# A change to a kernel

A Trainium2 kernel in raw Bass. Each change is traced through the code before it is run; then its result is given, and at the end why.

## The inputs

From the reference program:

~~~python
kernel_name = 'mk_prb_d1_jaxref_r4_9e46e3'
_drawn_inputs = setup_inputs
def setup_inputs(seed: int=0):
    np.random.seed(seed)
    _w = jnp.asarray
    def _L0_attn_setup():
        import jax, jax.numpy as jnp
        import numpy as np
        B, T, D, H = (2, 512, 256, 16)
        key = jax.random.key(seed)
        k0, k1, k2, k3 = jax.random.split(key, 4)
        s = 0.02
        return {'x': jax.random.normal(k0, (B, T, D), dtype=jnp.float32), 'Wqkv': jax.random.normal(k1, (3 * D, D), dtype=jnp.float32) * s, 'Wout': jax.random.normal(k2, (D, D), dtype=jnp.float32) * s, 'bout': jax.random.normal(k3, (D,), dtype=jnp.float32) * s}
    _L0_attn_in = _L0_attn_setup()
    def _L0_ffn_setup():
        import jax, jax.numpy as jnp
        import numpy as np
        BLOCK = 16
        _GRID = jnp.array([0.0, 0.5, 1.0, 1.5, 2.0, 3.0, 4.0, 6.0], dtype=jnp.float32)
        _MID = jnp.array([0.25, 0.75, 1.25, 1.75, 2.5, 3.5, 5.0], dtype=jnp.float32)
        def fp4_quant_dequant(x):
            shape = x.shape
            xb = x.reshape(shape[:-1] + (shape[-1] // BLOCK, BLOCK))
            scale = jnp.max(jnp.abs(xb), axis=-1, keepdims=True) / 6.0
            scale = jnp.maximum(scale, jnp.float32(1e-12))
            xn = xb / scale
            idx = jnp.searchsorted(_MID, jnp.abs(xn))
            q = _GRID[idx] * jnp.sign(xn) * scale
            return q.reshape(shape)
        def fp4_linear(x, w):
            xq = fp4_quant_dequant(x)
            wq = fp4_quant_dequant(w)
            return jnp.einsum('bsk,nk->bsn', xq, wq)
        key = jax.random.key(seed)
        k1, k2, k3, k4 = jax.random.split(key, 4)
        H, I = (256, 704)
        x = jax.random.normal(k1, (4, 1024, H), dtype=jnp.float32)
        w_gate = jax.random.normal(k2, (I, H), dtype=jnp.float32) * 0.02
        w_up = jax.random.normal(k3, (I, H), dtype=jnp.float32) * 0.02
        w_down = jax.random.normal(k4, (H, I), dtype=jnp.float32) * 0.02
        return {'x': x, 'w_gate': w_gate, 'w_up': w_up, 'w_down': w_down}
    _L0_ffn_in = _L0_ffn_setup()
    _d = {'L0_attn_x': _L0_attn_in['x'], 'L0_attn_Wqkv': _L0_attn_in['Wqkv'], 'L0_attn_Wout': _L0_attn_in['Wout'], 'L0_attn_bout': _L0_attn_in['bout'], 'L0_ffn_w_gate': _L0_ffn_in['w_gate'], 'L0_ffn_w_up': _L0_ffn_in['w_up'], 'L0_ffn_w_down': _L0_ffn_in['w_down']}
    _x0 = _d['L0_attn_x']
    _d['L0_attn_x'] = jax.random.normal(jax.random.fold_in(jax.random.key(seed), 1), (4, 2048, 256), dtype=_x0.dtype)
    del _x0
    return _d
def setup_inputs(seed=0):
    import zlib
    import numpy as np
    out = dict(_drawn_inputs(seed))
    spreads = {}
    factors = {'L0_attn_Wqkv': 8.0,
     'L0_attn_Wout': 8.0,
     'L0_attn_bout': 62.08,
     'L0_ffn_w_gate': 8.0,
     'L0_ffn_w_up': 8.0,
     'L0_ffn_w_down': 8.0}
    for name, (base, spread) in spreads.items():
        noise = np.random.default_rng([zlib.crc32(name.encode()), seed]).standard_normal(out[name].shape)
        drawn = base * np.exp(spread * noise) if base else spread * noise
        out[name] = jnp.asarray(drawn.astype(out[name].dtype))
    for name, factor in factors.items():
        out[name] = (out[name] * factor).astype(out[name].dtype)
    return out
~~~

## The kernel

This version passes the check below. Parts that the changes do not touch are left out, as marked.

~~~python
import struct
from contextlib import ExitStack
import concourse.bass as bass
from concourse import mybir
F32 = mybir.dt.float32
F32R = mybir.dt.float32r
BF16 = mybir.dt.bfloat16
F16 = mybir.dt.float16
I32 = mybir.dt.int32
ALU = mybir.AluOpType
ACT = mybir.ActivationFunctionType
AX_X = mybir.AxisListType.X
P = 128
B, T, D = 4, 2048, 256
H = 16
DH = D // H
I = 704
NTOK = B * T
KD = D // P
# ... lines 20 to 29 left out
HG = 4
NHG = H // HG
SLOT = 32
QC = 512
NQC = T // QC
NKB = T // P
PARTS = 2
SHIFT_PARTS = 2
ROWS = P // 2
STACK_AT = DH
UNIT = 2.0 ** 15
# ... lines 41 to 43 left out
GRP = 512
GT = GRP // P
ICH = I // 2
NCB = ICH // QBLK
PRIMED = 1
def prime(nc, semaphores):
    block = nc.Block()
# ... lines 51 to 72 left out
    def __init__(self, eng, sem, base, total):
        self.eng, self.sem, self.base, self.total, self.n = eng, sem, base, total, 0
# ... lines 75 to 90 left out
class GatedWeights:
    def __init__(self, nc, ctx, once, wts):
        def sb(name, shape, dt=F32):
            return ctx.enter_context(nc.sbuf_tensor(name, shape, dt))
# ... lines 95 to 100 left out
        self.cleared, self.ld = once("w_cleared"), [once(f"w_ld{k}") for k in range(3)]
# ... lines 102 to 111 left out
        for pair in range(ITILES // 2):
# ... lines 113 to 115 left out
    def clear(self, pool):
        pool.memset(self.w[0][:, 5 * D:], 0.0).then_inc(self.cleared, 1)
        pool.memset(self.w[1][:, 5 * D:], 0.0).then_inc(self.cleared, 1)
        pool.memset(self.w[2][:, :], 0.0).then_inc(self.cleared, 1)
    def load(self, sp, sources):
        full = (I // P) * P
        for k in range(2):
            sp.wait_ge(self.cleared, k + 1)
            sp.dma_start(self.w[k][:, 0:5 * D].rearrange("p (o k) -> p o k", k=D),
                         sources[k][0:full, :].rearrange("(o p) k -> p o k", p=P)).then_inc(self.ld[k], 16)
            sp.dma_start(self.w[k][0:I - full, 5 * D:], sources[k][full:I, :]).then_inc(self.ld[k], 16)
        sp.wait_ge(self.cleared, 3)
        sp.dma_start(self.w[2][:, :].rearrange("p (o n) -> p o n", o=KD)[:, :, 0:I],
                     sources[2].rearrange("(o p) n -> p o n", p=P)).then_inc(self.ld[2], 16)
# ... lines 130 to 164 left out
    def fill(self, pe, f, bank, banks, ident):
        k, sources, _, _ = self.fills[f]
        pe.wait_ge(self.quantised, k + 1)
        if f >= banks:
            pe.wait_ge(self.lo_made, f - banks + 1)
        for n, src in enumerate(sources):
            last = pe.transpose(bank[:, n * P:(n + 1) * P], src, ident[:, :])
        last.then_inc(self.filled, 1)
    def high(self, act, f, bank):
        _, _, hi, _ = self.fills[f]
        act.wait_ge(self.filled, f + 1)
        act.activation(hi, as_filled(bank, hi), ACT.Copy).then_inc(self.hi_made, 1)
    def low(self, dve, f, bank):
# ... lines 178 to 184 stand in the diff
        qkv_in = sb("qkv_in", [P, 3 * KD, D])
        out_in = sb("out_in", [P, KD, D])
        ones, spread = sb("w_ones", [P, P]), sb("w_spread", [P, 2, P])
        qk_amax, qk_floor, qk_scale = sb("w_qk_amax", [P, 2]), sb("w_qk_floor", [P, 2]), sb("w_qk_scale", [P, 2])
        banks = [ctx.enter_context(nc.psum_tensor(f"w_bank{i}", [P, 512], F32)) for i in range(4)]
        amax_bank = ctx.enter_context(nc.psum_tensor("w_amax_bank", [P, 512], F32))
# ... lines 191 to 197 left out
        block = ctx.enter_context(nc.Block())
        @block.gpsimd
        def _(pool):
            pool.memset(ident[:, :], 0.0).then_inc(identity_made, 1)
            pool.memset(ones[:, :], 1.0).then_inc(ones_made, 1)
            pool.wait_ge(identity_made, 1)
# ... lines 204 to 209 stand in the diff
            for o in range(KD):
                for hg in range(NHG):
# ... lines 212 to 235 left out
        def _(dve):
# ... lines 237 to 262 left out
            for f, (_, hi, lo, _, _) in enumerate(fills):
                if lo is not None:
                    dve.wait_ge(hi_made, f + 1)
# ... lines 266 to 272 stand in the diff
        def sb(name, shape, dt=F32):
            return ctx.enter_context(nc.sbuf_tensor(name, shape, dt))
        def two(name, shape, dt=F32):
            return [sb(f"{name}{p}", shape, dt) for p in range(2)]
        def sems(name):
            return [sem(f"{name}{p}") for p in range(2)]
# ... lines 279 to 282 left out
        var_eps = two("a_var_eps", [P, GT])
        xt_hi = two("a_xt_hi", [P, KD, GRP], F32R)
        xt_lo = two("a_xt_lo", [P, KD, GRP], F32R)
# ... lines 286 to 291 stand in the diff
        spare = [XT[:, kk, :] for kk in range(KD)] + [QK[:, o, :] for o in range(4)]
        consts = once("a_consts")
        x_ld, var_ready, rstd_ready, xn_ready, norm_st = (
            [once(f"a_x_ld{p}") for p in range(2)], sems("a_var_ready"), sems("a_rstd_ready"), sems("a_xn_ready"), sems("a_norm_st"))
        xt_ps, xt_hi_done, xt_lo_done = sems("a_xt_ps"), sems("a_xt_hi_done"), sems("a_xt_lo_done")
        qk_ps = [sems(f"a_qk_ps{h}_") for h in range(2)]
# ... lines 298 to 303 stand in the diff
        def over_groups(body):
            for g in range(groups):
                body(g // 2, g % 2, lambda k: g + k < groups)
        def later(r, p, k):
            return r + (p + k) // 2, (p + k) % 2
        prime(nc, primed)
        block = ctx.enter_context(nc.Block())
        @block.gpsimd
        def _(pool):
# ... lines 313 to 316 left out
            def make_rstd(r, p):
                pool.wait_ge(var_ready[p], r + 1 + PRIMED)
                pool.tensor_tensor(mean_rstd[p][:, :, 1], var_eps[p][:, :], minus_half[:, :], ALU.pow).then_inc(rstd_ready[p], 1)
            pool.memset(minus_half[:, :], -0.5).then_inc(consts, 1)
            pool.wait_ge(consts, 1)
            load_x(0, 0)
            load_x(0, 1)
# ... lines 324 to 340 stand in the diff
                ch = Chain(dve, dve_own, (r * 2 + p) * own + PRIMED, own)
                dve.wait_ge(x_ld[p], r * 16 + 16)
                for k in range(GT):
                    ins = dve.bn_stats(stats[p][:, k, :], x_in[p][:, k, :])
# ... lines 345 to 396 left out
        def _(pe):
            def turn(r, p):
# ... lines 399 to 401 left out
                for kk in range(KD):
                    for k in range(GT):
                        ins = pe.transpose(XT[:, kk, k * P:(k + 1) * P], xn[p][:, k, kk * P:(kk + 1) * P], ident[:, :])
                ins.then_inc(xt_ps[p], 1)
            turn(0, 0)
            def body(r, p, ahead):
                before = later(r, p, -1)
# ... lines 409 to 414 stand in the diff
                        for n, (w, m, kk) in enumerate(terms):
                            ins = pe.matmul(QK[:, o, :], w[:, kk, o * P:(o + 1) * P], m[:, kk, :],
                                            start=n == 0, stop=n == len(terms) - 1)
                    ins.then_inc(qk_ps[h][p], 1)
# ... lines 419 to 427 left out
                ins.then_inc(v_ps[p], 1)
            over_groups(body)
            last = later(0, 0, groups - 1)
# ... lines 431 to 436 stand in the diff
            def turned_high(r, p):
                act.wait_ge(xt_ps[p], r + 1 + PRIMED)
                act.activation(xt_hi[p][:, :, :], XT[:, :, :], ACT.Copy).then_inc(xt_hi_done[p], 1)
            act.wait_ge(consts, 1)
            turned_high(0, 0)
            def body(r, p, ahead):
                act.wait_ge(parts_st[p], r * (16 * 2 * PARTS) + PRIMED)
                for h in range(2):
                    s = slice(2 * h, 2 * h + 2)
                    act.wait_ge(qk_ps[h][p], r + 1 + PRIMED)
# ... lines 447 to 452 stand in the diff
            over_groups(body)
            for f in range(len(gated_w.fills)):
                gated_w.high(act, f, spare[f % len(spare)])
        @block.sync
        def _(sp):
            def store_norm(r, p):
# ... lines 459 to 464 stand in the diff
                g = r * 2 + p
                tokens = bass.ds(g * GRP, GRP)
                for k, done in enumerate((part0_done, part1_done)):
                    for h, name in enumerate(("q", "k")):
# ... lines 469 to 471 left out
                        sp.dma_start(dram[name][k, :, tokens].rearrange("(o p) t -> p o t", p=P),
                                     part[k][p][:, s, :]).then_inc(parts_st[p], 16)
                    if k == 1 and ahead(2):
                        store_norm(*later(r, p, 2))
# ... lines 476 to 487 stand in the diff
    for at, k in enumerate(order):
        eng.dma_start(dst[at * DH:(at + 1) * DH, :, :],
                      src[k, bass.ds(h * DH, heads * DH), tokens].rearrange("(h d) t -> d h t", d=DH)).then_inc(sem, 16)
def load_pairs(eng, dst, src, order, hg, tokens, sem):
    for e in range(2):
        for n, k in enumerate(order):
            at = e * ROWS + STACK_AT + n * DH
            eng.dma_start(dst[at:at + DH, :, :],
# ... lines 496 to 518 stand in the diff
            return ctx.enter_context(nc.sbuf_tensor(name, shape, dt))
        self.row_turned, self.minus_max = sb("m_row_turned", [P, P]), sb("m_minus_max", [P, P])
        self.minus_unit = sb("m_minus_unit", [P, 1])
        self.part = [sb(f"m_part{k}", [P, P], F16) for k in range(SHIFT_PARTS)]
        self.turned, self.negated = once("m_turned"), once("m_negated")
        self.part0, self.part1, self.st = once("m_part0"), once("m_part1"), once("m_st")
        self.primed = [self.turned, self.negated, self.part0, self.part1]
        self.dmas = SHIFT_PARTS * (P // SLOT)
# ... lines 527 to 534 left out
    def store(self, pool, n, dram):
        pool.wait_ge(self.part1, n + 1 + PRIMED)
        for k in range(SHIFT_PARTS):
            rows = dram["shift"][k, bass.ds(n * MAX_HEADS, MAX_HEADS), :].rearrange("h (i t) -> (h i) t", t=P)
            for a in range(P // SLOT):
                at = slice(a * SLOT, (a + 1) * SLOT)
                pool.dma_start(rows[:, at].rearrange("(c r) s -> r c s", r=SLOT),
                               self.part[k][at, :].rearrange("r (c s) -> r c s", s=SLOT)).then_inc(self.st, 16)
    def stored(self, eng, n):
        eng.wait_ge(self.st, 16 * self.dmas * (n + 1))
class Ahead:
    def __init__(self, nc, ctx, once, dram, x_rows, bout, last_shift):
        self.dram, self.x_rows, self.bout, self.last_shift = dram, x_rows, bout, last_shift
        self.primed = []
        def sem(name):
            self.primed.append(once(name))
            return self.primed[-1]
        def sems(name):
            return [sem(f"{name}{p}") for p in range(2)]
        def sb(name, shape, dt=F32):
            return ctx.enter_context(nc.sbuf_tensor(name, shape, dt))
        def two(name, shape, dt=F32):
            return [sb(f"{name}{p}", shape, dt) for p in range(2)]
        self.q_st, self.k_st = two("q_st", [P, HG // 2, QC], F16), two("k_st", [P, HG // 2, T], F16)
        self.quarter, self.future = sb("quarter", [P, SLOT], BF16), sb("future", [P, P], BF16)
        self.v_in, self.v_sb = sb("v_in", [P, NKB, D]), two("v_sb", [P, NKB, HG * SLOT])
        self.x_in, self.bias, self.norm = sb("x_in", [P, XRING, D]), sb("bias", [P, D]), sb("norm", [P, ALL, 2])
        self.consts, self.q_zeroed, self.bias_ld, self.norm_ld = once("consts"), once("q_zeroed"), once("bias_ld"), once("norm_ld")
        self.v_slots, self.k_units = once("v_slots"), [once(f"k_units{p}") for p in range(2)]
        self.group_ld, self.q_ld, self.v_ld, self.v_ready = sems("group_ld"), sems("q_ld"), sem("v_ld"), sem("v_ready")
# ... lines 565 to 614 left out
    def load_first(self, sp):
        sp.dma_start(self.norm[:, :, :], self.dram["norm"]).then_inc(self.norm_ld, 16)
        sp.dma_start(self.bias[:, :], self.bout.rearrange("(a n) -> a n", a=1).to_broadcast([P, D])).then_inc(self.bias_ld, 16)
        self.load_keys(sp, 0)
        sp.wait_ge(self.q_zeroed, 4)
        self.load_queries(sp, 0)
# ... lines 621 to 786 stand in the diff
        self.group = b * NHG + hg
        self.chunk = self.group * NQC + c
        self.diagonal = j >= c * (QC // P)
        self.skip = max(0, j * P - c * QC)
        self.width = QC - self.skip
        self.first, self.last = j == 0, (j + 1) * P == (c + 1) * QC
        self.early, self.late = [], []
TILES = T // P
ALL = B * TILES
MARKS = 40
STEP_COST = -85
# ... lines 798 to 808 left out
    ends, total = [], 0
# ... lines 810 to 812 left out
    at = 0
# ... lines 814 to 823 left out
DOWN_AT = (38, 4)
# ... lines 825 to 834 left out
def projected_at(t, side):
    g = t - PROJ_FROM
# ... lines 837 to 843 stand in the diff
    fb = D // QBLK
    hb = I // QBLK
    inside = sum(projected_at(t, side) is not None for t in range(ALL) for side in range(2))
    primed = []
    sem = loop_sems(primed)
    with ExitStack() as ctx:
        def sb(name, shape, dt=F32):
            return ctx.enter_context(nc.sbuf_tensor(name, shape, dt))
        def two(name, shape, dt=F32):
            return [sb(f"{name}{p}", shape, dt) for p in range(2)]
        def ps(name, shape):
            return ctx.enter_context(nc.psum_tensor(name, shape, F32))
        def sems(name):
            return [sem(f"{name}{p}") for p in range(2)]
        q_st, k_st, quarter, future, v_in, v_sb = ahead.q_st, ahead.k_st, ahead.quarter, ahead.future, ahead.v_in, ahead.v_sb
        probs = [[sb(f"probs{h}_{n}", [P, 2, QC]) for n in range(PROBS)] for h in range(2)]
        o_turned = two("o_turned", [P, QC])
# ... lines 861 to 872 stand in the diff
        xt_hi, xt_lo = sb("xt_hi", [P, KD * P], F32R), sb("xt_lo", [P, KD * P], F32R)
        gate_sb, below = two("gate_sb", [P, ICH]), two("below", [P, ICH])
# ... lines 875 to 879 left out
        consts, bias_ld, norm_ld = ahead.consts, ahead.bias_ld, ahead.norm_ld
        group_ld, q_ld, v_ld, v_ready, x_ld = ahead.group_ld, ahead.q_ld, ahead.v_ld, ahead.v_ready, ahead.x_ld
        scored, exped = sems("scored"), sems("exped")
# ... lines 883 to 892 left out
        dve_own, aside = sem("dve_own"), once("aside")
# ... lines 894 to 899 left out
        block = ctx.enter_context(nc.Block())
# ... lines 901 to 906 left out
            def store(m, tiles):
                sp.wait_ge(y_final, m + tiles + PRIMED)
                b, at = divmod(m, TILES)
                sp.dma_start(out_rows[bass.ds(m * P, tiles * P), :].rearrange("(k p) d -> p k d", p=P),
                             y[:, at:at + tiles, :]).then_inc(y_st, 16)
# ... lines 912 to 1316 left out
def bass_attention_beside_fp4_gated_layer(nc, x, Wqkv, Wout, bout, w_gate, w_up, w_down, out):
    x_rows = x.rearrange("b t d -> (b t) d")
    out_rows = out.rearrange("b t d -> (b t) d")
    dram = {
# ... lines 1321 to 1326 stand in the diff
    with ExitStack() as ctx:
        def sem(name):
            return ctx.enter_context(nc.semaphore(name))
        def loop_sems(primed):
# ... lines 1331 to 1334 left out
        def sb(name, shape, dt=F32):
            return ctx.enter_context(nc.sbuf_tensor(name, shape, dt))
        ident, exp_scale = sb("ident", [P, P]), sb("exp_scale", [P, 1])
        wts = {"out": sb("w_out", [P, NHG // 2, D])}
        for half in ("hi", "lo"):
# ... lines 1340 to 1355 stand in the diff
    import numpy as _np
    import concourse.bacc as _bacc
# ... lines 1358 to 1361 left out
    for name in _INS:
        a = _np.ascontiguousarray(inputs[name])
        arrays[f"in_{name}_dram"] = a
        args.append(nc.dram_tensor(f"in_{name}_dram", a.shape, _mybir.dt.from_np(a.dtype), kind="ExternalInput").ap())
    for i, (shape, dtype) in enumerate(_OUTS):
        dt = _mybir.dt.from_np(_np.dtype(dtype))
        args.append(nc.dram_tensor(f"out_{i}_dram", shape, dt, kind="ExternalOutput").ap())
# ... lines 1369 to 1372 left out
~~~

## The check

Each version is built for the chip and then run in the instruction-level simulator with its race detector on. The run must end, and the outputs must be finite and agree with the reference within bounds. A version can fail by a data race, a semaphore race, a deadlock, NaN or inf, wrong values, a read of memory that it has not written, or a refusal by the build. The simulator fills memory that was never written with NaN and refuses most reads of bytes that still belong to an earlier tile.

## Change 1, to the kernel above

~~~diff
--- before.py
+++ after.py
@@ -178,7 +178,7 @@
         _, _, hi, lo = self.fills[f]
         dve.wait_ge(self.hi_made, f + 1)
         dve.tensor_tensor(lo, as_filled(bank, hi), hi.bitcast(F32), ALU.subtract).then_inc(self.lo_made, 1)
-def weights_phase(nc, sem, wts, gated_w, ident, exp_scale, Wqkv, Wout, sources):
+def weights_phase(nc, sem, wts, gated_w, stacks, ident, exp_scale, Wqkv, Wout, sources):
     with ExitStack() as ctx:
         def sb(name, shape, dt=F32):
             return ctx.enter_context(nc.sbuf_tensor(name, shape, dt))
@@ -204,6 +204,7 @@
             pool.affine_select(out=ident[:, :], in_=ident[:, :], compare_op=ALU.not_equal, fill=1.0, base=0,
                                pattern=[[-1, P]], channel_multiplier=1).then_inc(identity_made, 1)
             gated_w.clear(pool)
+            stacks.clear(pool, 0)
         @block.sync
         def _(sp):
             sp.dma_start(qkv_in[:, :, :], Wqkv.rearrange("(o p) k -> p o k", p=P)).then_inc(qkv_ld, 16)
@@ -266,7 +267,8 @@
                     dve.tensor_tensor(lo, as_filled(banks[f][:, :], hi), hi.bitcast(F32), ALU.subtract)
             ch.close()
 SCALES_IN, STEPS_IN, ADD_IN, TAKE_IN = (0, 1, 5), (2, 6, 9), (3, 7, 10), (4, 8, 11)
-def projection_phase(nc, once, loop_sems, wts, gated_w, ident, x_rows, dram):
+FIRST_LOADS_IN = (7, 9)
+def projection_phase(nc, once, loop_sems, wts, gated_w, ident, x_rows, dram, stacks):
     primed = []
     sem = loop_sems(primed)
     with ExitStack() as ctx:
@@ -286,6 +288,8 @@
         part = [two(f"a_part{k}_", [P, 4, GRP], F16) for k in range(PARTS)]
         v_out = two("a_v", [P, GT, D])
         minus_half = sb("a_minus_half", [P, GT])
+        k_whole, k_diff = two("a_k", [P, 2, GRP]), sb("a_k_diff", [P, 2, GRP // 2])
+        diff_part = [two(f"a_k_diff_part{k}_", [P, 2, GRP // 2], F16) for k in range(PARTS)]
         XT = ctx.enter_context(nc.psum_tensor("a_XT", [P, KD, GRP], F32))
         QK = ctx.enter_context(nc.psum_tensor("a_QK", [P, 4, GRP], F32))
         V = ctx.enter_context(nc.psum_tensor("a_V", [P, GT, D], F32))
@@ -298,6 +302,8 @@
         part0_done = [sems(f"a_part0_done{h}_") for h in range(2)]
         part1_done = [sems(f"a_part1_done{h}_") for h in range(2)]
         parts_st, v_ps, v_done, v_st = sems("a_parts_st"), sems("a_v_ps"), sems("a_v_done"), sems("a_v_st")
+        k_copied, k_differenced, diff_st = sems("a_k_copied"), sems("a_k_differenced"), sems("a_diff_st")
+        diff_part0, diff_part1 = sems("a_diff_part0_"), sems("a_diff_part1_")
         dve_own, aside = sem("a_dve_own"), once("a_aside")
         own = 2
         groups = NTOK // GRP
@@ -324,17 +330,35 @@
             make_rstd(0, 0)
             make_rstd(0, 1)
             load_x(1, 0)
+            stacks.clear(pool, 1)
+            stacks.masks(pool, ident)
+            def key_differences(r, p):
+                blocks = k_whole[p][:, :, :].rearrange("p o (n e k) -> p (o n) e k", e=2, k=PAIR)
+                before = later(r, p, -1)
+                pool.wait_ge(k_copied[p], r + 1 + PRIMED)
+                pool.wait_ge(diff_part1[before[1]], before[0] + 1 + PRIMED)
+                pool.tensor_tensor(k_diff[:, :, :].rearrange("p o (n k) -> p (o n) k", k=PAIR), blocks[:, :, 1, :],
+                                   blocks[:, :, 0, :], ALU.subtract).then_inc(k_differenced[p], 1)
+                pool.wait_ge(k_differenced[p], r + 1 + PRIMED)
+                pool.wait_ge(diff_st[p], r * (16 * PARTS) + PRIMED)
+                pool.tensor_copy(diff_part[0][p][:, :, :], k_diff[:, :, :]).then_inc(diff_part0[p], 1)
+                pool.wait_ge(diff_part0[p], r + 1 + PRIMED)
+                pool.tensor_tensor(diff_part[1][p][:, :, :], k_diff[:, :, :], diff_part[0][p][:, :, :], ALU.subtract) \
+                    .then_inc(diff_part1[p], 1)
             def body(r, p, ahead):
                 if ahead(2):
                     make_rstd(*later(r, p, 2))
                 if ahead(3):
                     load_x(*later(r, p, 3))
                 g = 2 * r + p
+                if g:
+                    key_differences(*later(r, p, -1))
                 if g in TAKE_IN:
                     gated_w.rescale(pool, TAKE_IN.index(g))
                 if g in SCALES_IN:
                     gated_w.normalise(pool, SCALES_IN.index(g))
             over_groups(body)
+            key_differences(*later(0, 0, groups - 1))
         @block.vector
         def _(dve):
             def statistics(r, p):
@@ -409,6 +433,8 @@
                 pe.wait_ge(xt_lo_done[p], r + 1 + PRIMED)
                 for h in range(2):
                     pe.wait_ge(part1_done[h][before[1]], before[0] + 1 + PRIMED)
+                    if h == 1:
+                        pe.wait_ge(k_copied[before[1]], before[0] + 1 + PRIMED)
                     for o in (2 * h, 2 * h + 1):
                         terms = [(w, m, kk) for kk in range(KD) for w, m in
                                  ((wts["qkv_hi"], xt_hi[p]), (wts["qkv_hi"], xt_lo[p]), (wts["qkv_lo"], xt_hi[p]))]
@@ -431,6 +457,8 @@
             for f in range(len(gated_w.fills)):
                 if f in (KD, KD + 2):
                     pe.wait_ge(part1_done[(f - KD) // 2][last[1]], last[0] + 1 + PRIMED)
+                if f == KD + 2:
+                    pe.wait_ge(k_copied[last[1]], last[0] + 1 + PRIMED)
                 gated_w.fill(pe, f, spare[f % len(spare)], len(spare), ident)
         @block.scalar
         def _(act):
@@ -447,6 +475,8 @@
                     act.activation(part[0][p][:, s, :], QK[:, s, :], ACT.Copy).then_inc(part0_done[h][p], 1)
                 if ahead(1):
                     turned_high(*later(r, p, 1))
+                act.wait_ge(k_differenced[p], r + PRIMED)
+                act.activation(k_whole[p][:, :, :], QK[:, 2:4, :], ACT.Copy).then_inc(k_copied[p], 1)
                 act.wait_ge(v_ps[p], r + 1 + PRIMED)
                 act.wait_ge(v_st[p], r * 16 + PRIMED)
                 act.activation(v_out[p][:, :, :], V[:, :, :], ACT.Copy).then_inc(v_done[p], 1)
@@ -459,6 +489,11 @@
                 sp.wait_ge(consts, 1)
                 sp.wait_ge(rstd_ready[p], r + 1 + PRIMED)
                 sp.dma_start(dram["norm"][:, bass.ds((r * 2 + p) * GT, GT), :], mean_rstd[p][:, :, :]).then_inc(norm_st[p], 16)
+            def store_differences(r, p):
+                for k, done in enumerate((diff_part0, diff_part1)):
+                    sp.wait_ge(done[p], r + 1 + PRIMED)
+                    sp.dma_start(dram["kd"][k, :, bass.ds((r * 2 + p) * GRP // 2, GRP // 2)].rearrange("(o p) t -> p o t", p=P),
+                                 diff_part[k][p][:, :, :]).then_inc(diff_st[p], 16)
             store_norm(0, 0)
             store_norm(0, 1)
             def body(r, p, ahead):
@@ -476,12 +511,21 @@
                 sp.wait_ge(consts, 1)
                 sp.wait_ge(v_done[p], r + 1 + PRIMED)
                 sp.dma_start(dram["v"][:, bass.ds(g * GT, GT), :], v_out[p][:, :, :]).then_inc(v_st[p], 16)
+                if g:
+                    store_differences(*later(r, p, -1))
+                if g in FIRST_LOADS_IN:
+                    for half in range(2):
+                        sp.wait_ge(parts_st[half], T // GRP // 2 * (16 * 2 * PARTS) + PRIMED)
+                        sp.wait_ge(diff_st[half], T // GRP // 2 * (16 * PARTS) + PRIMED)
+                    stacks.load(sp, 0, FIRST_LOADS_IN.index(g), dram)
             over_groups(body)
+            store_differences(*later(0, 0, groups - 1))
             for p in range(2):
                 rounds = groups // 2
                 sp.wait_ge(norm_st[p], 16 * rounds + PRIMED)
                 sp.wait_ge(parts_st[p], 16 * 2 * PARTS * rounds + PRIMED)
                 sp.wait_ge(v_st[p], 16 * rounds + PRIMED)
+                sp.wait_ge(diff_st[p], 16 * PARTS * rounds + PRIMED)
 Q_STACK, K_STACK = (0, 1, 0), (0, 0, 1)
 STACK_DMAS = 2 * len(Q_STACK)
 def load_stack(eng, dst, src, order, h, heads, tokens, sem):
@@ -496,23 +540,63 @@
                           src[k, hg * HG * DH:(hg + 1) * HG * DH, tokens].rearrange("(p e d) t -> e d p t", e=2, d=DH)[e]) \
                 .then_inc(sem, 16)
 PAIR = P // 2
-MAX_Q, MAX_K = Q_STACK, K_STACK
-MAX_ROWS = 3 * DH
-MAX_SECOND = P // 2
 MAX_LOAD = 2
-MAX_KEYS = 1024
-MAX_BUFS = 4
-MAX_EXCESS = 8
-MAX_LEAD = 2
+MAX_COLS = T // 2
+MAX_HALF = MAX_COLS // 2
+MAX_EXCESS = 6
+MAX_LEAD = 1
 MAX_HEADS = 8
+class MaxUnit:
+    def __init__(self, block, buf, at):
+        self.block, self.buf, self.at = block, buf, at
+        self.cols = (block + 1) * PAIR
+        self.banks = [(buf, b) for b in range(at // MAX_HALF, (at + self.cols - 1) // MAX_HALF + 1)]
+        self.cuts = [(c, min(self.cols, c + MAX_HALF)) for c in range(0, self.cols, MAX_HALF)]
 def max_units():
     units = []
-    for i in range(NKB):
-        for k0 in range(0, (i + 1) * P, MAX_KEYS):
-            units.append((i, k0, min(MAX_KEYS, (i + 1) * P - k0), k0 > 0))
-    units.sort(key=lambda unit: -unit[2])
-    half = len(units) // 2
-    return [unit for pair in zip(units[:half], units[:half - 1:-1]) for unit in pair]
+    wide = [(i, NKB + NKB // 2 - 1 - i) for i in range(NKB - 1, NKB - NKB // 4 - 1, -1)]
+    narrow = [(i, NKB // 2 - 1 - i) for i in range(NKB // 2 - 1, NKB // 4 - 1, -1)]
+    for n, pair in enumerate(wide):
+        units += [MaxUnit(i, buf, 0) for buf, i in enumerate(pair)]
+        if n % 2 == 0:
+            units += [MaxUnit(i, buf, at) for buf in range(2) for at, i in zip((0, MAX_HALF), narrow[n + buf])]
+    return units
+class MaxStacks:
+    def __init__(self, once, shared):
+        self.shared = shared
+        self.q, self.k = ([tile[:, p * T:(p + 1) * T].bitcast(F16).rearrange("p (h t) -> p h t", h=MAX_LOAD) for p in range(2)]
+                          for tile in shared)
+        self.cleared, self.ld = once("m_cleared"), [once(f"m_stack_ld{p}") for p in range(2)]
+        self.dmas = 2 * (len(Q_STACK) + len(K_STACK))
+    def allocate(self, nc, ctx, once):
+        self.masked, self.future = (ctx.enter_context(nc.sbuf_tensor("m_masked", [P, P], BF16)),
+                                    ctx.enter_context(nc.sbuf_tensor("m_future", [P, PAIR], BF16)))
+        self.consts = once("m_consts")
+    def clear(self, pool, which):
+        for e in range(2):
+            pool.memset(self.shared[which][e * ROWS + SLOT:(e + 1) * ROWS, :], 0.0).then_inc(self.cleared, 1)
+    def masks(self, pool, ident):
+        pool.memset(self.future[:, :], 0.0).then_inc(self.consts, 1)
+        pool.tensor_copy(self.masked[:, :], ident[:, :]).then_inc(self.consts, 1)
+        pool.wait_ge(self.consts, 2)
+        for e in range(2):
+            rows = slice(e * PAIR, (e + 1) * PAIR)
+            pool.affine_select(out=self.future[rows, :], in_=self.future[rows, :], compare_op=ALU.is_ge, fill=-1e30, base=0,
+                               pattern=[[-1, PAIR]], channel_multiplier=1).then_inc(self.consts, 1)
+        pool.affine_select(out=self.masked[PAIR:P, 0:PAIR], in_=self.masked[PAIR:P, 0:PAIR], compare_op=ALU.is_ge, fill=1.0,
+                           base=PAIR - 2, pattern=[[0, PAIR]], channel_multiplier=-1).then_inc(self.consts, 1)
+        pool.affine_select(out=self.masked[PAIR:P, PAIR:P], in_=self.masked[PAIR:P, PAIR:P], compare_op=ALU.is_ge, fill=0.0,
+                           base=PAIR - 2, pattern=[[0, PAIR]], channel_multiplier=-1).then_inc(self.consts, 1)
+        pool.wait_ge(self.consts, 6)
+        pool.affine_select(out=self.future[PAIR:P, :], in_=self.future[PAIR:P, :], compare_op=ALU.is_ge, fill=-1e30, base=PAIR - 2,
+                           pattern=[[0, PAIR]], channel_multiplier=-1).then_inc(self.consts, 1)
+    def load(self, sp, b, load, dram):
+        p, head = load % 2, load * MAX_LOAD
+        sp.wait_ge(self.cleared, 4)
+        load_stack(sp, self.q[p], dram["q"], Q_STACK, head, MAX_LOAD, bass.ds(b * T, T), self.ld[p])
+        load_stack(sp, self.k[p], dram["k"], K_STACK, head, MAX_LOAD, bass.ds(b * T, T), self.ld[p])
+        load_stack(sp, self.q[p][ROWS:P, :, :], dram["q"], Q_STACK, head, MAX_LOAD, bass.ds(b * T, T), self.ld[p])
+        load_stack(sp, self.k[p][ROWS:P, :, 0:T // 2], dram["kd"], K_STACK, head, MAX_LOAD, bass.ds(b * T // 2, T // 2), self.ld[p])
 class LastShift:
     def __init__(self, nc, ctx, once):
         def sb(name, shape, dt=F32):
@@ -621,166 +705,126 @@
         self.load_values(sp, 0)
         self.load_tile(sp, 0)
         self.load_tile(sp, 1)
-def shift_phase(nc, once, loop_sems, ident, dram, ahead, last_shift):
+def shift_phase(nc, once, loop_sems, dram, ahead, last_shift, stacks, ident):
     units = max_units()
-    assert len(units) % MAX_EXCESS == 0 and MAX_HEADS * NKB == P
-    split = MAX_KEYS // P
+    assert sorted(unit.block for unit in units) == list(range(NKB)) and MAX_HEADS * NKB == P
     primed = []
     sem = loop_sems(primed)
     with ExitStack() as ctx:
         def sb(name, shape, dt=F32):
             return ctx.enter_context(nc.sbuf_tensor(name, shape, dt))
-        def two(name, shape, dt=F32):
-            return [sb(f"{name}{p}", shape, dt) for p in range(2)]
-        def sems(name, n=2):
-            return [sem(f"{name}{p}") for p in range(n)]
-        q_diff, q_st, k_st = (two("m_q_diff", [P, MAX_LOAD, T], F16), two("m_q", [P, MAX_LOAD, T], F16),
-                              two("m_k", [P, MAX_LOAD, T], F16))
-        excess = [sb(f"m_excess{u}", [P, MAX_KEYS // 2]) for u in range(MAX_EXCESS)]
-        row_max, second_max = sb("m_row_max", [P, MAX_HEADS, NKB]), sb("m_second_max", [P, MAX_HEADS, NKB - split])
+        q_st, k_st, masked, future = stacks.q, stacks.k, stacks.masked, stacks.future
+        excess = [sb(f"m_excess{u}", [P, MAX_COLS]) for u in range(MAX_EXCESS)]
+        row_max = sb("m_row_max", [P, MAX_HEADS, NKB])
         row_turned = last_shift.row_turned
-        ident_bf, future, zero = sb("m_ident", [P, P], BF16), sb("m_future", [P, P], BF16), sb("m_zero", [P, 1], F16)
-        S = [ctx.enter_context(nc.psum_tensor(f"m_S{u}", [P, MAX_KEYS // 2], F32)) for u in range(MAX_BUFS)]
-        DIFF = [ctx.enter_context(nc.psum_tensor(f"m_DIFF{u}", [P, MAX_KEYS // 2], F32)) for u in range(MAX_BUFS)]
-        consts, zeroed, stack_ld, stack_free = once("m_consts"), [once(f"m_zeroed{p}") for p in range(2)], sems("m_stack_ld"), sems("m_stack_free")
-        q_ld, q_negated = sems("m_q_ld"), sems("m_q_negated")
-        differed, exceeded = sems("m_differed", MAX_BUFS), sems("m_exceeded", MAX_BUFS)
-        scored, reduced = sems("m_scored", MAX_BUFS), sems("m_reduced", MAX_EXCESS)
-        joined, turned, negated = sem("m_joined"), last_shift.turned, last_shift.negated
-        aside = once("m_aside")
+        S = [ctx.enter_context(nc.psum_tensor(f"m_S{u}", [P, MAX_COLS], F32)) for u in range(2)]
+        DIFF = [ctx.enter_context(nc.psum_tensor(f"m_DIFF{u}", [P, MAX_COLS], F32)) for u in range(2)]
+        stack_free = [sem(f"m_stack_free{p}") for p in range(2)]
+        differed, exceeded, scored, reduced = sem("m_differed"), sem("m_exceeded"), sem("m_scored"), sem("m_reduced")
+        turned, negated = last_shift.turned, last_shift.negated
+        unit_made, aside = once("m_unit_made"), once("m_aside")
         rounds = H // MAX_HEADS
         loads = MAX_HEADS // MAX_LOAD
         per_load = MAX_LOAD * len(units)
-        load_dmas = len(MAX_Q) + 2 * len(MAX_K)
         prime(nc, primed + ahead.primed + last_shift.primed)
         block = ctx.enter_context(nc.Block())
         def loads_before(n, load):
             return n * (loads // 2) + load // 2
-        round_units = [(h, *unit) for h in range(MAX_HEADS) for unit in units]
-        def uses(n, u, bufs):
-            return n * (len(round_units) // bufs) + u // bufs + 1
+        round_units = [(h, unit) for h in range(MAX_HEADS) for unit in units]
+        total = B * rounds * len(round_units)
+        def before(n, u):
+            return n * len(round_units) + u
+        def holders(n, u):
+            banks = set(round_units[u][1].banks)
+            for back in range(1, len(units)):
+                if before(n, u) >= back and banks & set(round_units[u - back][1].banks):
+                    return before(n, u) - back + 1
+            return 0
         @block.gpsimd
         def _(pool):
-            rows = slice(MAX_SECOND, MAX_SECOND + MAX_ROWS)
-            pool.memset(ident_bf[:, :], 0.0).then_inc(consts, 1)
-            pool.memset(future[:, :], 0.0).then_inc(consts, 1)
-            pool.memset(zero[:, :], 0.0).then_inc(consts, 1)
-            pool.memset(last_shift.minus_unit[:, :], -1.0 / UNIT).then_inc(consts, 1)
-            pool.wait_ge(consts, 4)
-            pool.affine_select(out=ident_bf[:, :], in_=ident_bf[:, :], compare_op=ALU.not_equal, fill=1.0, base=0,
-                               pattern=[[-1, P]], channel_multiplier=1).then_inc(consts, 1)
-            pool.affine_select(out=future[:, :], in_=future[:, :], compare_op=ALU.is_ge, fill=-1e30, base=0,
-                               pattern=[[-1, P]], channel_multiplier=1).then_inc(consts, 1)
-            def negate(n, load):
-                p = load % 2
-                pool.wait_ge(q_ld[p], loads_before(n, load) * (16 * len(MAX_Q)) + 16 * len(MAX_Q) + PRIMED)
-                pool.wait_ge(stack_free[p], loads_before(n, load) + PRIMED)
-                pool.tensor_tensor(q_diff[p][rows, :, :], zero[rows, 0:1].unsqueeze(2).to_broadcast([MAX_ROWS, MAX_LOAD, T]),
-                                   q_st[p][rows, :, :], ALU.subtract).then_inc(q_negated[p], 1)
-            def store(n, negates):
-                for p in range(2):
-                    pool.wait_ge(q_negated[p], negates + PRIMED)
+            pool.memset(last_shift.minus_unit[:, :], -1.0 / UNIT).then_inc(unit_made, 1)
+            pool.wait_ge(unit_made, 1)
+            ahead.fill(pool, ident)
+            for n in range(B * rounds - 1):
                 last_shift.split(pool, n)
                 last_shift.store(pool, n, dram)
                 last_shift.stored(pool, n)
-            pool.wait_ge(consts, 6)
-            for load in range(2):
-                negate(0, load)
-            ahead.fill(pool, ident)
-            for n in range(B * rounds - 1):
-                for load in range(2, loads):
-                    negate(n, load)
-                for load in range(2):
-                    negate(n + 1, load)
-                store(n, loads_before(n + 1, 1) + 1)
-            for load in range(2, loads):
-                negate(B * rounds - 1, load)
-            for p in range(2):
-                pool.wait_ge(q_negated[p], loads_before(B * rounds, 0) + PRIMED)
             ahead.place_v(pool, 0)
         @block.sync
         def _(sp):
-            for b in range(B):
-                for r in range(rounds):
-                    n = b * rounds + r
-                    for load in range(loads):
-                        p = load % 2
-                        sp.wait_ge(zeroed[p], 3)
-                        sp.wait_ge(stack_free[p], loads_before(n, load) + PRIMED)
-                        head = r * MAX_HEADS + load * MAX_LOAD
-                        load_stack(sp, q_st[p][MAX_SECOND:P, :, :], dram["q"], MAX_Q, head, MAX_LOAD, bass.ds(b * T, T), q_ld[p])
-                        load_stack(sp, k_st[p][:, :, 0:T - PAIR], dram["k"], MAX_K, head, MAX_LOAD, bass.ds(b * T + PAIR, T - PAIR),
-                                   stack_ld[p])
-                        load_stack(sp, k_st[p][MAX_SECOND:P, :, :], dram["k"], MAX_K, head, MAX_LOAD, bass.ds(b * T, T), stack_ld[p])
-                        load_stack(sp, q_diff[p], dram["q"], MAX_Q, head, MAX_LOAD, bass.ds(b * T, T), stack_ld[p])
+            for n in range(B * rounds):
+                b, r = divmod(n, rounds)
+                for load in range(loads):
+                    if n or load >= 2:
+                        sp.wait_ge(stack_free[load % 2], loads_before(n, load) + PRIMED)
+                        stacks.load(sp, b, r * loads + load, dram)
             ahead.load_first(sp)
         @block.tensor
         def _(pe):
-            def product(out, q, h, i, k0, keys, mask):
-                of = k_st[h // MAX_LOAD % 2][:, h % MAX_LOAD, k0:k0 + 2 * keys].rearrange("r (n k) -> r n k", k=P)[:, :, 0:PAIR]
-                ins = pe.matmul(out[:, 0:keys], q[:, h % MAX_LOAD, i * P:(i + 1) * P], of, start=True, stop=mask is None)
-                if mask is not None:
-                    ins = pe.matmul(out[:, keys - PAIR:keys], ident_bf[:, :], mask, start=False, stop=True)
-                return ins
-            def differences(n, u):
-                h, i, k0, keys, _ = round_units[u]
+            def difference(n, u, c0, c1):
+                h, unit = round_units[u]
+                pe.matmul(DIFF[unit.buf][:, unit.at + c0:unit.at + c1],
+                          q_st[h // MAX_LOAD % 2][PAIR:P, h % MAX_LOAD, unit.block * P:(unit.block + 1) * P],
+                          k_st[h // MAX_LOAD % 2][PAIR:P, h % MAX_LOAD, c0:c1], start=True, stop=c1 < unit.cols)
+            def score(n, u, c0, c1):
+                h, unit = round_units[u]
+                k = k_st[h // MAX_LOAD % 2][0:PAIR, h % MAX_LOAD, :].rearrange("r (n k) -> r n k", k=P)[:, :, 0:PAIR]
+                pe.matmul(S[unit.buf][:, unit.at + c0:unit.at + c1],
+                          q_st[h // MAX_LOAD % 2][0:PAIR, h % MAX_LOAD, unit.block * P:(unit.block + 1) * P],
+                          k[:, c0 // PAIR:c1 // PAIR, :], start=True, stop=c1 < unit.cols)
+            def masks(out, unit, rows, done):
+                end = unit.at + unit.cols
+                pe.matmul(out[unit.buf][:, end - PAIR:end], masked[rows, :], future[rows, :],
+                          start=False, stop=True).then_inc(done, 1)
+            def difference_ready(n, u):
+                h, unit = round_units[u]
                 if u % per_load == 0:
                     load = h // MAX_LOAD
-                    pe.wait_ge(stack_ld[load % 2], loads_before(n, load) * (16 * load_dmas) + 16 * load_dmas + PRIMED)
-                    pe.wait_ge(q_negated[load % 2], loads_before(n, load) + 1 + PRIMED)
-                pe.wait_ge(exceeded[u % MAX_BUFS], uses(n, u - MAX_BUFS, MAX_BUFS) + PRIMED)
-                product(DIFF[u % MAX_BUFS], q_diff[h // MAX_LOAD % 2], h, i, k0, keys // 2,
-                        future[:, PAIR:P] if k0 + keys == (i + 1) * P else None).then_inc(differed[u % MAX_BUFS], 1)
-            def scores(n, u):
-                h, i, k0, keys, _ = round_units[u]
-                last = u - MAX_BUFS
-                pe.wait_ge(reduced[last % MAX_EXCESS], uses(n, last, MAX_EXCESS) + PRIMED)
-                product(S[u % MAX_BUFS], q_st[h // MAX_LOAD % 2], h, i, k0, keys // 2,
-                        future[:, 0:PAIR] if k0 + keys == (i + 1) * P else None).then_inc(scored[u % MAX_BUFS], 1)
-            pe.wait_ge(consts, 6)
-            for b in range(B):
-                for r in range(rounds):
-                    n = b * rounds + r
-                    for u in range(MAX_LEAD):
-                        differences(n, u)
-                    for u in range(len(round_units)):
-                        if u + MAX_LEAD < len(round_units):
-                            differences(n, u + MAX_LEAD)
-                        scores(n, u)
+                    pe.wait_ge(stacks.ld[load % 2], (loads_before(n, load) + 1) * (16 * stacks.dmas))
+                pe.wait_ge(exceeded, holders(n, u) + PRIMED)
+            pe.wait_ge(stacks.consts, 7)
+            for g in range(-MAX_LEAD, total):
+                later, now = g + MAX_LEAD, g
+                lead = divmod(later, len(round_units)) if later < total else None
+                at = divmod(now, len(round_units)) if now >= 0 else None
+                lead_cuts = round_units[lead[1]][1].cuts if lead else []
+                cuts = round_units[at[1]][1].cuts if at else []
+                if lead:
+                    difference_ready(*lead)
+                if at:
+                    pe.wait_ge(reduced, holders(*at) + PRIMED)
+                for c in range(max(len(lead_cuts), len(cuts))):
+                    if c < len(lead_cuts):
+                        difference(*lead, *lead_cuts[c])
+                    if c < len(cuts):
+                        score(*at, *cuts[c])
+                if lead:
+                    masks(DIFF, round_units[lead[1]][1], slice(PAIR, P), differed)
+                if at:
+                    masks(S, round_units[at[1]][1], slice(0, PAIR), scored)
         @block.scalar
         def _(act):
-            for b in range(B):
-                for r in range(rounds):
-                    n = b * rounds + r
-                    for u, (h, i, k0, keys, _) in enumerate(round_units):
-                        act.wait_ge(differed[u % MAX_BUFS], uses(n, u, MAX_BUFS) + PRIMED)
-                        act.wait_ge(reduced[u % MAX_EXCESS], uses(n, u - MAX_EXCESS, MAX_EXCESS) + PRIMED)
-                        act.activation(excess[u % MAX_EXCESS][:, 0:keys // 2], DIFF[u % MAX_BUFS][:, 0:keys // 2], ACT.Relu) \
-                            .then_inc(exceeded[u % MAX_BUFS], 1)
+            for n in range(B * rounds):
+                for u, (h, unit) in enumerate(round_units):
+                    act.wait_ge(differed, before(n, u) + 1 + PRIMED)
+                    if before(n, u) >= MAX_EXCESS:
+                        act.wait_ge(reduced, before(n, u) - MAX_EXCESS + 1 + PRIMED)
+                    act.activation(excess[before(n, u) % MAX_EXCESS][:, 0:unit.cols],
+                                   DIFF[unit.buf][:, unit.at:unit.at + unit.cols], ACT.Relu).then_inc(exceeded, 1)
         @block.vector
         def _(dve):
-            for p in range(2):
-                for stack in (q_diff[p], q_st[p], k_st[p]):
-                    dve.memset(stack[:, :, :].bitcast(F32), 0.0).then_inc(zeroed[p], 1)
-            for b in range(B):
-                for r in range(rounds):
-                    n = b * rounds + r
-                    for u, (h, i, k0, keys, second) in enumerate(round_units):
-                        larger = excess[u % MAX_EXCESS][:, 0:keys // 2]
-                        column = second_max[:, h, i - split:i - split + 1] if second else row_max[:, h, i:i + 1]
-                        dve.wait_ge(scored[u % MAX_BUFS], uses(n, u, MAX_BUFS) + PRIMED)
-                        dve.wait_ge(exceeded[u % MAX_BUFS], uses(n, u, MAX_BUFS) + PRIMED)
-                        dve.sem_inc(stack_free[h // MAX_LOAD % 2] if (u + 1) % per_load == 0 else aside, 1)
-                        dve.tensor_tensor_reduce(larger, S[u % MAX_BUFS][:, 0:keys // 2], larger, 1.0, -3e38, ALU.add, ALU.max,
-                                                 column).then_inc(reduced[u % MAX_EXCESS], 1)
-                    for buf in range(MAX_EXCESS):
-                        dve.wait_ge(reduced[buf], uses(n, len(round_units) - 1, MAX_EXCESS) + PRIMED)
-                    dve.tensor_tensor(row_max[:, :, split:NKB], row_max[:, :, split:NKB], second_max[:, :, :],
-                                      ALU.max).then_inc(joined, 1)
-                    dve.wait_ge(joined, n + 1 + PRIMED)
-                    dve.wait_ge(negated, n + PRIMED)
-                    dve.transpose(row_turned[:, :], row_max[:, :, :].rearrange("p h i -> p (h i)")).then_inc(turned, 1)
-                    dve.wait_ge(turned, n + 1 + PRIMED)
+            for n in range(B * rounds):
+                for u, (h, unit) in enumerate(round_units):
+                    larger = excess[before(n, u) % MAX_EXCESS][:, 0:unit.cols]
+                    dve.wait_ge(scored, before(n, u) + 1 + PRIMED)
+                    dve.wait_ge(exceeded, before(n, u) + 1 + PRIMED)
+                    dve.sem_inc(stack_free[h // MAX_LOAD % 2] if (u + 1) % per_load == 0 else aside, 1)
+                    dve.tensor_tensor_reduce(larger, S[unit.buf][:, unit.at:unit.at + unit.cols], larger, 1.0, -3e38,
+                                             ALU.add, ALU.max, row_max[:, h, unit.block:unit.block + 1]).then_inc(reduced, 1)
+                dve.wait_ge(reduced, before(n, len(round_units)) + PRIMED)
+                dve.wait_ge(negated, n + PRIMED)
+                dve.transpose(row_turned[:, :], row_max[:, :, :].rearrange("p h i -> p (h i)")).then_inc(turned, 1)
+                dve.wait_ge(turned, n + 1 + PRIMED)
 class Step:
     def __init__(self, n, b, hg, c, j):
         self.n, self.b, self.hg, self.c, self.j = n, b, hg, c, j
@@ -837,7 +881,7 @@
     if g < 0 or g % TILES >= PROJ_TILES:
         return None
     return g // TILES * TILES + 2 * (g % TILES) + side
-def main_phase(nc, once, loop_sems, wts, ident, exp_scale, out_rows, dram, ahead, last_shift):
+def main_phase(nc, once, loop_sems, wts, ident, exp_scale, out_rows, dram, ahead, last_shift, shared):
     steps = attention_steps()
     chunks = B * NHG * NQC
     last_step = [st.n for st in steps if st.last]
@@ -861,12 +905,12 @@
         o_sum = sb("o_sum", [P, QC // SLOT, DH + 1])
         o_rsum = sb("o_rsum", [P, QC // SLOT])
         o_packed = sb("o_packed", [P, T])
-        o_heads = sb("o_heads", [P, NHG // 2, T])
+        o_heads = shared[0][:, :].rearrange("p (g t) -> p g t", t=T)
         S = [ps(f"S{h}", [P, 2, QC]) for h in range(2)]
         O = [ps(f"O{e}", [P, QC]) for e in range(2)]
         F = [ps(f"F{f}", [P, 512]) for f in range(2)]
         x_in, bias, norm = ahead.x_in, ahead.bias, ahead.norm
-        y = sb("y", [P, TILES, D])
+        y = shared[1][:, :].rearrange("p (n d) -> p n d", d=D)
         xn = sb("xn", [P, D])
         x_scale, x_rscale, x_amax = sb("x_scale", [P, fb]), sb("x_rscale", [P, fb]), sb("x_amax", [P, fb])
         x_norm, x_fp4, x_step, h_step = sb("x_norm", [P, D]), sb("x_fp4", [P, D]), sb("x_step", [P, D]), sb("h_step", [P, I])
@@ -1321,6 +1365,7 @@
         "norm": nc.dram_tensor("s_norm", (P, NTOK // P, 2), F32, kind="Internal").ap(),
         "q": nc.dram_tensor("s_q", (PARTS, D, NTOK), F16, kind="Internal").ap(),
         "k": nc.dram_tensor("s_k", (PARTS, D, NTOK), F16, kind="Internal").ap(),
+        "kd": nc.dram_tensor("s_kd", (PARTS, D, NTOK // 2), F16, kind="Internal").ap(),
         "v": nc.dram_tensor("s_v", (P, NTOK // P, D), F32, kind="Internal").ap(),
         "shift": nc.dram_tensor("s_shift", (SHIFT_PARTS, B * H, T), F16, kind="Internal").ap(),
     }
@@ -1340,16 +1385,19 @@
             wts["gate_" + half] = sb("w_gate_" + half, [P, KD, IPAD], F32R)
             wts["up_" + half] = sb("w_up_" + half, [P, KD, IPAD], F32R)
             wts["down_" + half] = sb("w_down_" + half, [P, ITILES, D], F32R)
+        shared = [sb(f"shared{n}", [P, 2 * T]) for n in range(2)]
+        stacks = MaxStacks(sem, shared)
+        stacks.allocate(nc, ctx, sem)
         with ExitStack() as first:
             for half in ("hi", "lo"):
                 wts["qkv_" + half] = first.enter_context(nc.sbuf_tensor("w_qkv_" + half, [P, KD, 3 * D], F32R))
             gated_w = GatedWeights(nc, first, sem, wts)
-            weights_phase(nc, sem, wts, gated_w, ident, exp_scale, Wqkv, Wout, (w_gate, w_up, w_down))
-            projection_phase(nc, sem, loop_sems, wts, gated_w, ident, x_rows, dram)
+            weights_phase(nc, sem, wts, gated_w, stacks, ident, exp_scale, Wqkv, Wout, (w_gate, w_up, w_down))
+            projection_phase(nc, sem, loop_sems, wts, gated_w, ident, x_rows, dram, stacks)
         last_shift = LastShift(nc, ctx, sem)
         ahead = Ahead(nc, ctx, sem, dram, x_rows, bout, last_shift)
-        shift_phase(nc, sem, loop_sems, ident, dram, ahead, last_shift)
-        main_phase(nc, sem, loop_sems, wts, ident, exp_scale, out_rows, dram, ahead, last_shift)
+        shift_phase(nc, sem, loop_sems, dram, ahead, last_shift, stacks, ident)
+        main_phase(nc, sem, loop_sems, wts, ident, exp_scale, out_rows, dram, ahead, last_shift, shared)
 _INS = ['L0_attn_x', 'L0_attn_Wqkv', 'L0_attn_Wout', 'L0_attn_bout', 'L0_ffn_w_gate', 'L0_ffn_w_up', 'L0_ffn_w_down']
 _OUTS = [((4, 2048, 256), 'float32')]
 def kernel(**inputs):
~~~

### Trace

1. Hunks, in order.
- `weights_phase` takes `stacks`; Pool adds `stacks.clear(pool, 0)` (`shared[0]`, `m_cleared`).
- `FIRST_LOADS_IN = (7, 9)`; new SBUF `k_whole`, `k_diff`, `diff_part`; semaphores `k_copied`, `k_differenced`, `diff_st`, `diff_part0`, `diff_part1`.
- Pool: `clear(pool, 1)`, `masks`, `key_differences`.
- PE waits on `k_copied` before rewriting `QK[:, 2:4]`.
- ACT copies `QK[:, 2:4, :]` to `k_whole[p]`.
- SP stores `dram["kd"]`, loads the first two stacks, waits on `diff_st`.
- `MaxUnit`, `max_units`, `MaxStacks` (`shared`, `m_masked`, `m_future`, `m_stack_ld`, `m_consts`).
- `shift_phase` rewritten: `S`, `DIFF` two tiles each of [128, 1024] fp32; single semaphores `differed`, `exceeded`, `scored`, `reduced`.
- `main_phase`: `o_heads`, `y` become views of `shared`.
- New DRAM `s_kd`; `shared` allocated in the outer scope.

2. The new ACT read of `QK`. Each `QK[:, o, :]` is 512 fp32, one bank; the copy reads the banks of o = 2 and 3. The printed ACT body for group g: wait `qk_ps[h][p]`, `act.activation(part[0][p][:, s, :], QK[:, s, :], ACT.Copy).then_inc(part0_done[h][p], 1)` for h = 0, 1; then `turned_high`; then `act.wait_ge(k_differenced[p], r + PRIMED)`; then the copy. Against the writer: ACT waited on `qk_ps[1][p]` earlier in the trip, and PE's next write waits on `k_copied[before[1]]` at `before[0] + 1 + PRIMED`. For g = 0, `later(0, 0, -1)` = (-1, 1), a wait for 1, met by the priming. For the spare banks, `f == KD + 2` = 4 is `QK[:, 2]`, covered by the added wait. The writer side closes.

3. Does another engine read those banks at the same time? PE waits on `part1_done[h]` before rewriting `QK[:, 2h:2h+2]`, so the maker of `part[1]` reads those banks. Of `part0_done` and `part1_done`, the printed ACT body increments only `part0_done`; the printed Pool body has no such instruction, and the Trainium skill ("PSUM — Partial Sum Buffer") states that GpSimd and DMA cannot reach PSUM and TensorE only writes it. That leaves DVE as the reader. The DVE line itself stands in left-out lines 345 to 396, and no hunk touches them. In the passing version ACT's last read of `QK[:, 2:4]` in a trip is the one that raises `part0_done[1][p]`, and `part[1]` is the remainder after `part[0]`, so DVE's read follows it.

4. What orders the new copy against that DVE read? Trip g = 0: after `part0_done[1][0]` reaches 2, ACT waits on `xt_ps[1]` >= 2, copies `XT`, waits on `k_differenced[0]` >= 1 (primed, passes at once), then reads `QK[:, 2:4]`. ACT has no wait on `part1_done[1][p]`. `xt_ps[1]` comes from PE's `turn`, and PE's printed wait on `part1_done[1]` is for the previous group only; its wait for this group comes one trip later. DVE cannot wait on `k_copied`, a new name in lines the diff leaves alone. Last trip g = 15: `ahead(1)` is false, so the copy follows the `part[0]` copy with only `k_differenced[1]` >= 8 between, which concerns group 13. So an ACT read and a DVE read of the same two banks, all 128 partitions, are unordered. The same PSUM page states that any two engines on one bank and quadrant collide, a ScalarE read with a VectorE read included, and that such readers get wrong data. This is a bank conflict from the first group on.

5. `key_differences` counts. For g = 1 it handles (0, 0): `k_copied[0]` >= 2; `diff_part1[1]` >= 1 (primed); after the subtract `k_differenced[0]` = 2. For group 1: `diff_part1[0]` >= 2 guards the single `k_diff`. `diff_st[p]` >= 32r + 1 guards `diff_part`, 2 DMAs of 16 per round. ACT's `k_differenced[p]` >= r + 1 frees `k_whole[p]`. All operands are SBUF, legal for Pool. Shapes: [128, 8, 64] on each side. Every same-engine read has its wait.

6. A cycle? Pool in trip g needs `k_copied` of g-1, after issuing `make_rstd(g+2)`; ACT of g needs the difference of g-2, issued in Pool's trip g-1. SP in trip g waits on `diff_part1` of g-1, and Pool needs `diff_st` of g-3, issued by SP in trip g-2. All point backwards.

7. First loads. At g = 7, SP waits `parts_st[half]` >= 2·64 + 1 = 129 and `diff_st[half]` >= 2·32 + 1 = 65. Groups 0 to 3 make batch 0. Later increments are already in flight: `parts_st[1]` has four rounds issued. Can 129 be met with round 1 incomplete? Round 2's stores follow ACT's wait for 129 on the same semaphore, and SP saw `part0_done` from after it; likewise round 2 of `diff_st` follows Pool's wait for 65. The count is therefore already passed in a known order, and the wait is unambiguous.

8. Stack coverage. `clear` zeroes partitions 32-63 and 96-127; `load_stack` writes 0-47 and 64-111 after `cleared` >= 4, all four memsets. PE reads 0-63 and 64-127. For `k[p]` the upper half is loaded in columns 0:1024 only, and `difference` reads `c1` <= 1024. Everything read is written. `dmas` = 12 equals four stacks of three DMAs; PE waits for 192·(k+1).

9. Units. `wide` = (15,8), (14,9), (13,10), (12,11); `narrow` = (7,0), (6,1), (5,2), (4,3). Order: 15, 8, 7, 0, 6, 1, 14, 9, 13, 10, 5, 2, 4, 3, 12, 11. Block 7 fills 512 columns at 0, block 0 has 64 at 512; every cut stays in one bank. `holders` finds the nearest earlier unit in a shared bank, and ACT and DVE finish in queue order, so one wait covers older users. PSUM use is 4 × 2 banks = 8. The mask matmul with `start=False` lands in the last cut, whose bits that cut set; other units' `start=True` come in other tiles between them. Row tiles: `DIFF` is written only from rows 64-127, `S` only from rows 0-63, so no bank has two row tiles.

10. Masks. `future[p, j]` is kept where j <= p in each half. In the upper half row 63 becomes -1e30 throughout; `masked[127, 0:64]` = 1 masks the difference for queries 0-63, and `masked[127, 64:128]` = 0. Query 127 needs no mask; query 126 has only column 63 masked. `S` for queries 64-127 gets a zero mask, as all first-half keys are past. Values agree, with `consts` reaching 7. The two selects on `masked` touch disjoint columns.

11. `excess` ring of 6: ACT waits `reduced` >= g - 5 + 1. `stack_free` rises after the waits on `scored` and `exceeded` of unit 31 of a load, when PE's reads are complete. `shared` in the main phase is reused across a block boundary; those writers are left out. The SBUF total cannot be formed.

12. Weighing. Steps 5 to 11 close. The one open fault is step 4: ACT's new read of `QK[:, 2:4, :]` is unordered with the DVE read that raises `part1_done[1][p]`, in the projection phase, ahead of all rewritten shift code. The forecast is a PSUM bank conflict reported as a data race.

Verdict before the run: it fails with a data race (chance of passing: 30 in 100).

### Result

The version failed with a data race.

~~~text
RaceCondition: Serialization hazard (Pool instruction with Q7 core 2 writing SBUF partitions 32-47 then Pool instruction with Q7 core 0 writing SBUF partitions 32-47): the earlier instruction is Pool instruction #11 and engine Pool is only synchronized with Pool instructions through #5 when the current instruction issues; two Q7 cores both reading, or both writing, the same 16 SBUF partitions at the same time can corrupt data and hang the Pool engine (seen on trn2 hardware). Make the Pool engine wait for the earlier instruction's completion before it issues the current one.
Earlier instruction:
I-60 :  PL Memset out=[dt.float32@down_in_set:[[1536, 128], [1, 1536]]] mode=Const constant=0  update:S[w_cleared]++1
Current instruction:
I-61 :  PL Memset out=[dt.float32@shared0_set+131072:[[4096, 32], [1, 4096]]] mode=Const constant=0  update:S[m_cleared]++1
~~~

## Trying a fix

I-60, Pool #11, is the last memset of `gated_w.clear`: it starts at partition 0, so core 2 writes 32-47. I-61, the first memset of `stacks.clear(pool, 0)`, starts at `SLOT` = 32, so core 0 writes 32-47. Pool is synchronized only through #5, and `wait_ge(identity_made, 1)` is its only printed wait there. The added `stacks.clear(pool, 0)` sets the fault off. Pool must wait for completion wherever the start partition changes. The same slip stands between the second of the two `make_rstd` calls and `stacks.clear(pool, 1)`, between that clear and `masks`, and between the last select of `masks`, at partition 64, and the loop's `make_rstd`. Waits at those boundaries keep the clears. Step 4's separate PSUM overlap, likely a DVE read, needs `part1_done[1][p]` before ACT's copy.

~~~diff
--- before.py
+++ after.py
@@ -205,4 +205,7 @@
                                pattern=[[-1, P]], channel_multiplier=1).then_inc(identity_made, 1)
             gated_w.clear(pool)
+            pool.wait_ge(identity_made, 2)
+            pool.wait_ge(ones_made, 1)
+            pool.wait_ge(gated_w.cleared, 3)
             stacks.clear(pool, 0)
         @block.sync
@@ -331,4 +334,6 @@
             make_rstd(0, 1)
             load_x(1, 0)
+            for p in range(2):
+                pool.wait_ge(rstd_ready[p], 1 + PRIMED)
             stacks.clear(pool, 1)
             stacks.masks(pool, ident)
@@ -476,4 +481,5 @@
                 if ahead(1):
                     turned_high(*later(r, p, 1))
+                act.wait_ge(part1_done[1][p], r + 1 + PRIMED)
                 act.wait_ge(k_differenced[p], r + PRIMED)
                 act.activation(k_whole[p][:, :, :], QK[:, 2:4, :], ACT.Copy).then_inc(k_copied[p], 1)
@@ -576,4 +582,5 @@
         for e in range(2):
             pool.memset(self.shared[which][e * ROWS + SLOT:(e + 1) * ROWS, :], 0.0).then_inc(self.cleared, 1)
+        pool.wait_ge(self.cleared, 2 * which + 2)
     def masks(self, pool, ident):
         pool.memset(self.future[:, :], 0.0).then_inc(self.consts, 1)
@@ -591,4 +598,5 @@
         pool.affine_select(out=self.future[PAIR:P, :], in_=self.future[PAIR:P, :], compare_op=ALU.is_ge, fill=-1e30, base=PAIR - 2,
                            pattern=[[0, PAIR]], channel_multiplier=-1).then_inc(self.consts, 1)
+        pool.wait_ge(self.consts, 7)
     def load(self, sp, b, load, dram):
         p, head = load % 2, load * MAX_LOAD
~~~

Every printed change of start partition on Pool now follows a completed count: 3 for `w_cleared`, 2 and 4 for `m_cleared`, 7 for `m_consts`. Pool's own earlier instructions supply these counts, so no cycle arises. ACT's added wait needs DVE work that `part0_done` has already released. The main risk is left-out `ahead.fill`: the removed `q_negated` waits used to stand between it and `last_shift.split`. The SBUF total and the main phase's views of `shared` are also unproven. Chance of passing: 62 in 100.

The patched version passed the check.

The pass confirms the patch, though not on a chip; it cures the fault and keeps the change. No hunk was tested alone. The waits on `identity_made` and `ones_made` likely add nothing to the one on `gated_w.cleared`. ACT's copy gives up overlap with DVE's read, a guess at left-out lines. "Every printed change of start partition" is false: inside `clear`, 32 becomes 96 without a wait, and inside `masks` the first two selects go from 0 to 64 without one, safely, as the partitions are disjoint. For the same reason "Pool must wait for completion wherever the start partition changes" is too strict. The list of counts also leaves out 2 on each `rstd_ready[p]`, ahead of `stacks.clear(pool, 1)`.

## Why change 1 failed

The rule comes from the message: two Q7 cores must not both write, or both read, the same 16 partitions at once, even in different tensors. The message reports harm on trn2. The Trainium skill ("GPSIMD Engine Reference") agrees that consecutive Pool instructions are no barrier between cores. Before the change the three memsets of `gated_w.clear` all started at partition 0, so each partition kept one core.

The trace in hindsight. The outcome was reached by a wrong cause. Step 4 decided it, with ACT's copy of `QK[:, 2:4, :]` against a DVE read; steps 3 and 4 rested on left-out DVE lines. The patched version no longer has that gap, since it adds `act.wait_ge(part1_done[1][p], r + 1 + PRIMED)`. Whether the gap alone fails was not run.

Step 12 is false in "Steps 5 to 11 close" and in "The one open fault is step 4": the Pool pair of the message was open, and it comes first, in the weights phase. Step 8 checked which partitions `clear` covers and never looked at the preceding Pool instruction.

To carry over. When a change adds a Pool compute instruction or moves the start partition of an operand, check the Pool instructions before and after it. Where two of them both write, or both read, the same partitions from operands with different start partitions, so that different cores serve them, look for a wait on the earlier one's completion, even if the tensors differ. This holds for a start at partition 0 too, as at the first memset of `masks` after `clear`.
